# A change to a kernel

A Trainium2 kernel in raw Bass. Each change is traced through the code before it is run; then its result is given, and at the end why.

## The inputs

From the reference program:

~~~python
kernel_name = 'mk_seq_postln_d1_jaxref_r8_9f8425'
~~~

The reference program's inputs, by name, type and shape:

~~~text
L0_attn_hidden_states: float32 [8, 512, 128]
L0_attn_Wq: float32 [128, 512]
L0_attn_Wk: float32 [128, 64]
L0_attn_Wv: float32 [128, 64]
L0_attn_Wo: float32 [256, 128]
L0_ffn_wqkv: float32 [2, 128, 1536]
L0_ffn_q_scale: float32 [2, 64]
L0_ffn_k_scale: float32 [2, 64]
L0_ffn_wo: float32 [2, 512, 128]
L0_ffn_ln_g: float32 [2, 128]
L0_ffn_ln_b: float32 [2, 128]
L0_ffn_w1: float32 [2, 128, 682]
L0_ffn_b1: float32 [2, 682]
L0_ffn_w2: float32 [2, 341, 128]
L0_ffn_b2: float32 [2, 128]
~~~

## The kernel

This version passes the check below. Parts that the changes do not touch are left out, as marked.

~~~python
from collections import namedtuple
from contextlib import ExitStack
import concourse.bass as bass
from concourse import mybir
ALU = mybir.AluOpType
ACT = mybir.ActivationFunctionType
F32 = mybir.dt.float32
F32R = mybir.dt.float32r
BF16 = mybir.dt.bfloat16
I32 = mybir.dt.int32
AX_X = mybir.AxisListType.X
P = 128
B, S, C = 8, 512, 128
TT = S // P
LN_EPS = 1e-5
H, KV, D = 8, 2, 32
G = H // KV
NQK = (H + KV) * D
# ... lines 19 to 22 left out
LAYERS, LH, LD, W = 2, 8, 64, 64
INNER = LH * LD
PAIRS = LH // 2
# ... lines 26 to 33 left out
    def __init__(self, sem, per, lead=1, unit=1):
        self.sem, self.per, self.lead, self.unit = sem, per, lead, unit
    def at(self, n, k):
        return n * (self.per * self.unit) + (self.lead * self.per + k) * self.unit
    def past(self, n, k, back=1):
        return n * (self.per * self.unit) + ((self.lead - back) * self.per + k) * self.unit
class TileSignal(Signal):
    def tile(self, n, t, k):
        return self.at(n, t * (self.per // TT) + k)
class Chain:
    def __init__(self, engine, sig, n, passed=None):
        self.engine, self.sig, self.n, self.count, self.passed = engine, sig, n, 0, passed
# ... lines 46 to 60 left out
def global_attention(nc, io, sems, memory, xtok, xs, ident):
    def sb(name, shape, dt=F32):
        return memory.enter_context(nc.sbuf_tensor(name, shape, dt))
# ... lines 64 to 68 left out
    ps = memory.enter_context(nc.psum_tensor("ps_a", [P, 8, 512], F32))
# ... lines 70 to 105 left out
    rden = sb("a_rden", [P, S])
# ... lines 107 to 180 left out
    def gpsimd(pool, following_part, early):
# ... lines 182 to 196 left out
        def gated(n, g):
# ... lines 198 to 201 left out
            pool.tensor_tensor(og[:, g, :], outs[:], rden[:], ALU.mult).then_inc(og_ready.sem, 1)
# ... lines 203 to 559 left out
    def vector(dve, following_part):
# ... lines 561 to 569 left out
        def rotate(n, p, split):
            dve.wait_ge(head_read.sem, head_read.at(n, PIECE["qkv", TT - 1] + 1))
            heads = qkv[p][:, :, 0:NQK].rearrange("p t (h d) -> p t h d", d=D)
            cos = rope[:, :, 0:1, :].to_broadcast([P, TT, NH, RD])
            sin = rope[:, :, 1:2, :].to_broadcast([P, TT, NH, RD])
            hr = RD // 2
            split.add(dve.tensor_tensor(rot[:, 0], heads[:, :, :, 0:RD], cos, ALU.mult))
            split.add(dve.tensor_tensor(rot[:, 1, :, :, 0:hr], heads[:, :, :, hr:RD], sin[:, :, :, 0:hr], ALU.mult))
            split(dve.tensor_tensor(rot[:, 1, :, :, hr:RD], heads[:, :, :, 0:hr], sin[:, :, :, hr:RD], ALU.mult))
            split.add(dve.tensor_tensor(heads[:, :, :, 0:RD], rot[:, 0], rot[:, 1], ALU.add))
# ... lines 580 to 584 left out
        def low_parts(n, p, split):
            heads = qkv[p][:, :, 0:NQK].rearrange("p t (h d) -> p t h d", d=D)
            split.settle()
            split.add(dve.tensor_tensor(q3[:, :, H:NH, D:2 * D].bitcast(F32R), heads[:, :, H:NH, :],
                                        q3[:, :, H:NH, 0:D], ALU.subtract))
            split.add(dve.tensor_tensor(q3[:, :, 0:H, 2 * D:].bitcast(F32R), heads[:, :, 0:H, :],
                                        q3[:, :, 0:H, 0:D], ALU.subtract))
        def silu(n, p, g, bank):
            dve.wait_ge(head_read.sem, head_read.at(n, PIECE["gate", g] + 1))
            dve.wait_ge(rden_link.sem, rden_link.past(n, 3 * g + 3, 2))
            dve.scalar_tensor_tensor(out=gate[p][:, g, :], in0=tanh[:], scalar=1.0,
                                     in1=ps[:, bank, :], op0=ALU.add, op1=ALU.mult).then_inc(gate_ready.sem, 1)
        def reciprocals(n, chain, g, half, ready=2):
            cols = slice(half * S // 2, (half + 1) * S // 2)
            if half == 0:
                dve.wait_ge(outs_ready.sem, outs_ready.at(n, 2 * g + ready))
                dve.wait_ge(og_ready.sem, og_ready.at(n, g))
            chain.add(dve.reciprocal(rden[:, cols], dens[:, cols]))
        def gates(n, p, chain, g):
            chain.settle()
            chain.add(dve.scalar_tensor_tensor(out=rden[:], in0=rden[:], scalar=0.5, in1=gate[p][:, g, :],
                                               op0=ALU.mult, op1=ALU.mult))
# ... lines 607 to 618 left out
        def normalise(n, norm):
            dve.wait_ge(rstd_link.sem, rstd_link.at(n, 2))
            for t in range(TT):
                norm.add(dve.tensor_scalar(y[:, t, :], y[:, t, :], mv[:, t, 0:1], rstd[:, 1, t:t + 1],
                                           ALU.subtract, ALU.mult))
            norm.settle_apart()
        def batch(n, p, cur, nxt, prev):
# ... lines 626 to 635 left out
            if prev:
                reciprocals(n - 1, rden_chain, 0, 0)
            M(2, 0)
            M(2, 1)
            if prev:
                reciprocals(n - 1, rden_chain, 0, 1)
# ... lines 642 to 656 left out
            if prev:
                reciprocals(n - 1, rden_chain, 1, 0)
                reciprocals(n - 1, rden_chain, 1, 1)
                gates(n - 1, 1 - p, rden_chain, 1)
            M(6, 0)
            M(6, 1)
            if prev:
                residual(n - 1, norm, BANK_OF["projected"])
                statistics(norm)
            if nxt:
                silu(n + 1, 1 - p, 1, BANK_OF["gate", 1])
            M(7, 0)
            if prev:
                normalise(n - 1, norm)
            M(7, 1)
            if prev:
                norm.add(dve.tensor_copy(xtok[:, bass.ds((n - 1) * TT, TT), :], y[:]))
        def head(n, p):
            split = Chain(dve, split_link, n, passed)
            rotate(n, p, split)
            high_parts(n, p, split)
            low_parts(n, p, split)
            for g in range(KV):
                silu(n, p, g, FIRST_BANKS[PIECE["gate", g] % len(FIRST_BANKS)])
        def drain(n, p):
            rden_chain = Chain(dve, rden_link, n, passed)
            norm = Chain(dve, norm_link, n, passed)
            for half in range(2):
                reciprocals(n, rden_chain, 0, half, 1)
            gates(n, p, rden_chain, 0)
            advance(following_part)
            advance(following_part)
            for half in range(2):
                reciprocals(n, rden_chain, 1, half)
            gates(n, p, rden_chain, 1)
            advance(following_part)
            residual(n, norm, HEAD_BANK)
            statistics(norm)
            advance(following_part)
            normalise(n, norm)
            norm.add(dve.tensor_copy(xtok[:, bass.ds(n * TT, TT), :], y[:]))
            for _ in following_part:
                pass
        over_batches(dve, head, batch, drain)
    return Programs(sync, gpsimd, tensor, scalar, vector, {"scores_read": (max_ready.sem, max_ready.at(B - 1, 2 * H)),
                                                           "g0_weighted": (pv_done.sem, pv_done.at(B - 1, TT)),
                                                           "weighted": (pv_done.sem, pv_done.at(B - 1, KV * TT))})
def windowed_ffn(nc, io, sems, memory, early, xtok, xs, ident, last):
    def sb(name, shape, dt=F32):
        return memory.enter_context(nc.sbuf_tensor(name, shape, dt))
    signals = []
    def signal(name, per, lead=1, unit=1):
        s = Signal(sems.enter_context(nc.semaphore(name)), per, lead, unit)
        signals.append(s)
        return s
    def tiled(name, each, unit=1):
        s = TileSignal(sems.enter_context(nc.semaphore(name)), TT * each, 2, unit)
        signals.append(s)
        return s
    ps = memory.enter_context(nc.psum_tensor("ps_b", [P, 8, 512], F32))
    QK_BANK, S_BANK, O_BANK = 0, 2, 4
    BANK = {"k": 5, "out": 5, "p0": 6, "v": 6, "p1": 7, "q": 7}
    H_LAG, QK_LAG, V_LAG, Q_LAG, K_LAG, S_LAG, P_LAG, PV_LAG, OUT_LAG = 0, 0, 0, 1, 2, 2, (4, 3), 4, 5
    SUM_LAG, ROT_LAG, QADD_LAG, KADD_LAG, POW_LAG, MIX_LAG = 1, 0, 1, 2, 2, 2
    MAX_LAG, EXP_LAG, DIV_LAG = 2, 2, 3
    wqkv, wo, qs, xpos, tab, mask, maskb, identb, mhalf = early
    hT = sb("b_hT", [P, TT, P])
    sq = sb("b_sq", [P, 2, 2 * INNER])
    ss = sb("b_ss", [P, TT, 2 * LH])
    rn = sb("b_rn", [P, TT, 2 * LH])
    rc = sb("b_rc", [P, 2, 2, INNER])
    rs = sb("b_rs", [P, 2, 2, INNER])
    qk = sb("b_qk", [P, 2, 2, INNER])
    v = sb("b_v", [P, TT, LH, LD])
    vmix = sb("b_vmix", [P, TT, LH, LD])
    qT = sb("b_qT", [P, 2, PAIRS, P])
    KROW = 960
    kT = sb("b_kT", [P, PAIRS, KROW])
    nmax = sb("b_nmax", [P, 2, LH])
    bias = sb("b_bias", [P, 2, LH])
# ... lines 737 to 743 stand in the diff
    cols = sb("c_cols", [P, NCOLS])
    hn = sb("c_hn", [P, TT, C])
    hg = sb("c_hg", [P, 2, S])
    gelu = sb("c_gelu", [P, HT, S])
    mid = sb("c_mid", [P, HT, S])
    stats = sb("c_stats", [P, TT, 6])
    mv = sb("c_mv", [P, TT, 2])
    rstd = sb("c_rstd", [P, 2, TT])
    fstats = sb("f_stats", [P, TT, 6])
    fmv = sb("f_mv", [P, 2, TT, 2])
    frstd = sb("f_rstd", [P, 2, 3, TT])
    BW, CW = 4, 4
    consts_in = sems.enter_context(nc.semaphore("b_consts_in"))
    consts_set = sems.enter_context(nc.semaphore("b_consts_set"))
    mhalf_set = sems.enter_context(nc.semaphore("b_mhalf_set"))
    consts_cast = sems.enter_context(nc.semaphore("b_consts_cast"))
    passed = sems.enter_context(nc.semaphore("b_passed"))
    bw_loaded = signal("bw_loaded", BW, unit=16)
    cw_loaded = signal("cw_loaded", CW, unit=16)
    tab_ready = signal("tab_ready", 6)
    h_ready = tiled("b_h_ready", 1)
    qk_done = tiled("b_qk_done", 1)
    v_done = tiled("b_v_done", 1)
    sq_ready = tiled("b_sq_ready", 1)
    ss_ready = tiled("b_ss_ready", 1)
    rn_link = tiled("b_rn_link", 2)
    rot_ready = tiled("b_rot_ready", 3)
    q_ready = tiled("b_q_ready", 1)
    k_link = tiled("b_k_link", 2)
    v_ready = tiled("b_v_ready", 1)
    vmix_ready = tiled("b_vmix_ready", 2, unit=16)
    q_turned = tiled("b_q_turned", 1)
    k_turned = tiled("b_k_turned", 1)
    qT_ready = tiled("b_qT_ready", 1)
    kT_ready = tiled("b_kT_ready", 1)
    s_done = tiled("b_s_done", 1)
    max_ready = tiled("b_max_ready", 1)
    bias_ready = tiled("b_bias_ready", 1)
    exp_ready = [tiled(f"b_exp_ready{r}", PAIRS) for r in range(2)]
    rden_ready = tiled("b_rden_ready", 1)
    p_ready = [tiled(f"b_p_ready{r}", 1) for r in range(2)]
    p_turned = [tiled(f"b_p_turned{r}", 1) for r in range(2)]
    pT_ready = [tiled(f"b_pT_ready{r}", 1) for r in range(2)]
    pv_done = tiled("b_pv_done", 1)
    oT_ready = tiled("b_oT_ready", 1)
    wo_done = tiled("b_wo_done", 1)
    x_added = tiled("b_x_added", 2)
    h_turned = signal("c_h_turned", 1)
    ln_link = signal("c_ln_link", 3 * TT)
    ln_rstd = signal("c_ln_rstd", 2)
    hn_turned = signal("c_hn_turned", 1)
    hg_ready = signal("c_hg_ready", 1, lead=2)
    up_done = signal("c_up_done", 2 * HT)
    gelu_ready = signal("c_gelu_ready", HT)
    mid_ready = signal("c_mid_ready", HT)
    down_done = signal("c_down_done", 1)
    x_out = signal("c_x_out", 2, lead=B)
    f_turned = signal("f_turned", 1)
    f_link = signal("f_link", 2 + 2 * TT)
    f_rstd = signal("f_rstd_ready", 4, lead=2)
    f_normed = signal("f_normed", TT, lead=2)
    f_stored = signal("f_stored", 1, unit=16)
    def over_tiles(engine, l, step, between=lambda i: None):
        for i in range(2 * TT):
            step(l * B + i // TT, i // TT, i % TT, lambda lag, i=i: lag <= i)
            between(i)
            if l == 0:
                yield
        with engine.Fori(0, B - 2) as m:
            for t in range(TT):
                step(m + (l * B + 2), m + 2, t, lambda lag: True)
        for i in range(OUT_LAG):
            step(l * B + (B + i // TT), B + i // TT, i % TT, lambda lag, i=i: lag > i)
            between(i - OUT_LAG)
    def back(n, t, lag):
        return n + (t - lag) // TT, (t - lag) % TT
    FIRST_TURN, FIRST_RESULT, SECOND_TURN = 1 - OUT_LAG, 2 - OUT_LAG, 3 - OUT_LAG
    TURN_BANK, NORM_BANK, UP_BANK, OUT_BANKS, DOWN_BANK = 0, 1, 2, (6, 1), 7
    def up_bank(n, i, a):
        return UP_BANK + 2 * ((n * HT + i) % 2) + a
    def up_before(n, i):
        return (n * HT + i - 2) // HT, (n * HT + i - 2) % HT
    def load_attention(sp, l):
        sp.dma_start(wqkv[:], io["wqkv"][l]).then_inc(bw_loaded.sem, 16)
        sp.dma_start(wo[:], io["lwo"][l].rearrange("(a p) c -> p a c", p=P)).then_inc(bw_loaded.sem, 16)
        sp.dma_start(qs[:, 0, :], io["qs"][l:l + 1, :].to_broadcast([P, LD])).then_inc(bw_loaded.sem, 16)
        sp.dma_start(qs[:, 1, :], io["ks"][l:l + 1, :].to_broadcast([P, LD])).then_inc(bw_loaded.sem, 16)
# ... lines 831 to 869 left out
    def prepare(pool):
        pool.memset(mhalf[:], -0.5).then_inc(mhalf_set, 1)
        pool.wait_ge(consts_in, 32)
        for i in range(2):
            for c in range(2):
                pool.tensor_copy(maskb[:, i, c], mask[:, i, c:c + 1, :].to_broadcast([P, PAIRS, P])).then_inc(consts_cast, 1)
        pool.tensor_copy(identb[:], ident[:]).then_inc(consts_cast, 1)
        tables(pool, 0)
    def tables(pool, l):
# ... lines 879 to 881 left out
        for j in range(2):
            s = qs[:, j:j + 1, :].to_broadcast([P, TT, LD])
            pool.tensor_tensor(tab[:, :, j, 0, :], xpos[:, :, j, 0, :], s, ALU.mult).then_inc(tab_ready.sem, 1)
            pool.tensor_tensor(tab[:, :, j, 1, 0:hd], xpos[:, :, j, 1, 0:hd], s[:, :, hd:LD], ALU.mult).then_inc(tab_ready.sem, 1)
            pool.tensor_tensor(tab[:, :, j, 1, hd:LD], xpos[:, :, j, 1, hd:LD], s[:, :, 0:hd], ALU.mult).then_inc(tab_ready.sem, 1)
    def gpsimd(pool):
# ... lines 888 to 897 left out
        def clamp(n, t):
            pool.wait_ge(ss_ready.sem, ss_ready.tile(n, t, 1))
            for r in range(2):
                pool.wait_ge(exp_ready[r].sem, exp_ready[r].tile(n, t - TT, PAIRS))
# ... lines 902 to 917 left out
        def scale_keys(n, t):
            x = qk[:, t % 2, 1, :].rearrange("p (h d) -> p h d", d=LD)
            nrm = rn[:, t, LH:].rearrange("p (h o) -> p h o", o=1).to_broadcast([P, LH, LD])
            pool.wait_ge(rn_link.sem, rn_link.tile(n, t, 2))
            pool.wait_ge(k_link.sem, k_link.tile(n, t, 1))
            pool.tensor_tensor(x, x, nrm, ALU.mult).then_inc(k_link.sem, 1)
        def step(n, b, t, there):
            if there(KADD_LAG):
                add_keys(*back(n, t, KADD_LAG))
            if there(POW_LAG):
                clamp(*back(n, t, POW_LAG))
            if there(H_LAG):
                copy_h(n, b, t)
            if there(POW_LAG):
                norms(*back(n, t, POW_LAG))
            if there(KADD_LAG):
                scale_keys(*back(n, t, KADD_LAG))
            if there(QADD_LAG):
                add_queries(*back(n, t, QADD_LAG))
        def scales(n):
            pool.wait_ge(ln_link.sem, ln_link.at(n, 2 * TT))
            pool.tensor_scalar(rstd[:, 0, :], mv[:, :, 1], LN_EPS, None, ALU.add).then_inc(ln_rstd.sem, 1)
            pool.wait_ge(ln_rstd.sem, ln_rstd.at(n, 1))
            pool.tensor_tensor(rstd[:, 1, :], rstd[:, 0, :], mhalf[:, 0:TT], ALU.pow).then_inc(ln_rstd.sem, 1)
        def final_scales(n):
            r, m = frstd[:, n % 2], fmv[:, n % 2]
            pool.wait_ge(f_link.sem, f_link.at(n, 2 + 2 * TT))
            pool.wait_ge(f_normed.sem, f_normed.at(n - 2, TT))
            pool.sem_inc(passed, 1)
            pool.tensor_scalar(r[:, 0, :], m[:, :, 1], LN_EPS, None, ALU.add).then_inc(f_rstd.sem, 1)
            pool.tensor_scalar(r[:, 2, :], m[:, :, 0], -1.0, None, ALU.mult).then_inc(f_rstd.sem, 1)
            pool.wait_ge(f_rstd.sem, f_rstd.at(n, 1))
            pool.tensor_tensor(r[:, 1, :], r[:, 0, :], mhalf[:, 0:TT], ALU.pow).then_inc(f_rstd.sem, 1)
            pool.wait_ge(f_rstd.sem, f_rstd.at(n, 3))
            pool.tensor_tensor(r[:, 2, :], r[:, 2, :], r[:, 1, :], ALU.mult).then_inc(f_rstd.sem, 1)
        def between(l, i):
            if l == 0 and i == 0:
                clear()
        pool.wait_ge(mhalf_set, 1)
        pool.wait_ge(*last["scores_read"])
        for l in range(LAYERS):
            yield from over_tiles(pool, l, step, lambda i, l=l: between(l, i))
            for b in range(B):
                scales(l * B + b)
                if b == 1 and l < LAYERS - 1:
                    tables(pool, l + 1)
                if l == LAYERS - 1 and b >= 3:
                    final_scales(b - 3)
            if l == LAYERS - 1:
                for b in range(B - 3, B):
                    final_scales(b)
    def tensor(pe):
        pe.wait_ge(consts_cast, 5)
        def x_bank(name):
            return ps[:, BANK[name], :]
        def project_qk(n, t):
            pe.wait_ge(h_ready.sem, h_ready.tile(n, t, 1))
            pe.wait_ge(rot_ready.sem, rot_ready.tile(n, t - 1, 3))
            for j in range(2):
                last = pe.matmul(ps[:, QK_BANK + j, :], hT[:, t, :], wqkv[:, j * INNER:(j + 1) * INNER],
                                 start=True, stop=True)
            last.then_inc(qk_done.sem, 1)
        def project_v(n, t, there):
            if there(P_LAG[0]):
                pe.wait_ge(pT_ready[0].sem, pT_ready[0].tile(n, t + V_LAG - P_LAG[0], 1))
            else:
                pe.wait_ge(v_ready.sem, v_ready.tile(n, t - 1, 1))
            pe.wait_ge(h_ready.sem, h_ready.tile(n, t, 1))
            pe.matmul(x_bank("v"), hT[:, t, :], wqkv[:, 2 * INNER:], start=True, stop=True).then_inc(v_done.sem, 1)
        def turn_q(n, t, there):
            if there(P_LAG[1]):
                pe.wait_ge(pT_ready[1].sem, pT_ready[1].tile(n, t + Q_LAG - P_LAG[1], 1))
            else:
                pe.wait_ge(qT_ready.sem, qT_ready.tile(n, t - 1, 1))
            pe.wait_ge(q_ready.sem, q_ready.tile(n, t, 1))
            for a in range(PAIRS):
                last = pe.transpose(x_bank("q")[:, a * P:(a + 1) * P], qk[:, t % 2, 0, a * P:(a + 1) * P], ident[:])
            last.then_inc(q_turned.sem, 1)
        def turn_k(n, t, there):
            if there(OUT_LAG + 1):
# ... lines 998 to 1003 stand in the diff
            last.then_inc(k_turned.sem, 1)
        def scores(n, t):
            pe.wait_ge(qT_ready.sem, qT_ready.tile(n, t, 1))
            pe.wait_ge(kT_ready.sem, kT_ready.tile(n, t, 1))
            for r in range(2):
                pe.wait_ge(exp_ready[r].sem, exp_ready[r].tile(n, t - 1, PAIRS))
            pe.sem_inc(passed, 1)
            for c in range(2):
                for r in range(2):
                    rows = slice(LD * r, LD * r + LD)
                    pe.matmul(ps[W * c:W * c + W, S_BANK + r, :], identb[rows, rows],
                              maskb[rows, 0 if t == 0 else 1, c].rearrange("p a s -> p (a s)"), start=True, stop=False)
            even, odd = t * W, TT * W + t * W
            before = TT * W + (t - 1) % TT * W
            for a in range(PAIRS):
                for c, other in ((0, before), (1, odd)):
                    for r in range(2):
                        rows = slice(LD * r, LD * r + LD)
                        k = kT[rows, a, even:even + 2 * (other - even)].rearrange("p (x y) -> p x y", x=2)[:, :, 0:W]
                        out = ps[W * c:W * c + W, S_BANK + r, a * P:(a + 1) * P].rearrange("p (x y) -> p x y", x=2)
                        last = pe.matmul(out, qT[rows, t % 2, a, W * c:W * c + W], k, start=False, stop=a == PAIRS - 1)
            last.then_inc(s_done.sem, 1)
        def turn_probs(n, t, r, there):
            if r == 0:
                if there(V_LAG + 1):
                    pe.wait_ge(v_ready.sem, v_ready.tile(n, t + P_LAG[0] - V_LAG - 1, 1))
                else:
                    pe.wait_ge(pT_ready[0].sem, pT_ready[0].tile(n, t - 1, 1))
            else:
                if there(Q_LAG + 1):
                    pe.wait_ge(qT_ready.sem, qT_ready.tile(n, t + P_LAG[1] - Q_LAG - 1, 1))
                else:
                    pe.wait_ge(pT_ready[1].sem, pT_ready[1].tile(n, t - 1, 1))
            pe.wait_ge(p_ready[r].sem, p_ready[r].tile(n, t, 1))
            for a in range(PAIRS):
                last = pe.transpose(x_bank(f"p{r}")[:, a * P:(a + 1) * P], probs[:, t % 2, r * PAIRS + a, :], ident[:])
            last.then_inc(p_turned[r].sem, 1)
        def weighted(n, t):
            for r in range(2):
                pe.wait_ge(pT_ready[r].sem, pT_ready[r].tile(n, t, 1))
            pe.wait_ge(vmix_ready.sem, vmix_ready.tile(n, t, 2))
            pe.wait_ge(oT_ready.sem, oT_ready.tile(n, t - 1, 1))
            for a in range(PAIRS):
                for c, values in ((0, vmix), (1, v)):
                    for r in range(2):
                        last = pe.matmul(ps[LD * r:LD * r + LD, O_BANK, a * P + W * c:a * P + W * c + W],
                                         values[:, t, 2 * a + r, :], pT[:, t % 2, r, a, W * c:W * c + W],
                                         start=True, stop=True)
            last.then_inc(pv_done.sem, 1)
        def out_project(n, t, there):
            if there(K_LAG):
                pe.wait_ge(kT_ready.sem, kT_ready.tile(n, t + OUT_LAG - K_LAG, 1))
            else:
                pe.wait_ge(x_added.sem, x_added.tile(n, t - 1, 2))
            pe.wait_ge(oT_ready.sem, oT_ready.tile(n, t, 1))
            for a in range(PAIRS):
                last = pe.matmul(x_bank("out")[:, 0:P], wo[:, a, :], oT[:, t % 2, a, :], start=(a == 0), stop=(a == PAIRS - 1))
            last.then_inc(wo_done.sem, 1)
        def step(n, b, t, there):
            if there(K_LAG):
                turn_k(*back(n, t, K_LAG), there)
            if there(QK_LAG):
                project_qk(*back(n, t, QK_LAG))
            if there(S_LAG):
                scores(*back(n, t, S_LAG))
            for r in range(2):
                if there(P_LAG[r]):
                    turn_probs(*back(n, t, P_LAG[r]), r, there)
            if there(OUT_LAG):
                out_project(*back(n, t, OUT_LAG), there)
            if there(V_LAG):
                project_v(*back(n, t, V_LAG), there)
            if there(Q_LAG):
                turn_q(*back(n, t, Q_LAG), there)
            if there(PV_LAG):
                weighted(*back(n, t, PV_LAG))
        def turn_h(n, b):
            if b == 0:
                pe.wait_ge(rot_ready.sem, rot_ready.at(n + B - 1, 3 * TT))
            pe.wait_ge(x_added.sem, x_added.at(n, 2 * TT))
            pe.wait_ge(ln_link.sem, ln_link.past(n, 3 * TT))
            pe.sem_inc(passed, 1)
            for t in range(TT):
                last = pe.transpose(ps[:, TURN_BANK, t * P:(t + 1) * P], xs[:, b, t * P:(t + 1) * P], ident[:])
            last.then_inc(h_turned.sem, 1)
        def turn_hn(n, b, final):
            if final and b >= 3:
                pe.wait_ge(f_link.sem, f_link.at(b - 3, 2))
            pe.wait_ge(ln_link.sem, ln_link.at(n, 3 * TT))
            pe.wait_ge(hg_ready.sem, hg_ready.at(n - 1, 1))
            pe.sem_inc(passed, 1)
            for t in range(TT):
                last = pe.transpose(ps[:, NORM_BANK, t * P:(t + 1) * P], hn[:, t, :], ident[:])
            last.then_inc(hn_turned.sem, 1)
        def up(n, b, i):
            m = HSIZE[i]
            pe.wait_ge(hg_ready.sem, hg_ready.at(n, 1))
            if b == 0 and i == 1:
                pe.wait_ge(x_added.sem, x_added.at(n + B - 1, 2 * TT))
            k, j = up_before(n, i)
            if k >= 0:
                pe.wait_ge(mid_ready.sem, mid_ready.at(k, j + 1))
            pe.sem_inc(passed, 1)
            for a in (1, 0):
                pe.matmul(ps[0:m, up_bank(n, i, a), :], w1[:, a * HID + i * P:a * HID + i * P + m], hg[:, n % 2],
                          start=True, stop=True).then_inc(up_done.sem, 1)
        def down(n, i):
            m = HSIZE[i]
            pe.wait_ge(mid_ready.sem, mid_ready.at(n, i + 1))
            if i == 0:
                pe.wait_ge(x_out.sem, x_out.at(n - 1, 2))
                pe.sem_inc(passed, 1)
            last = pe.matmul(ps[:, DOWN_BANK, :], w2[0:m, i, :], mid[0:m, i, :], start=(i == 0), stop=(i == HT - 1))
            if i == HT - 1:
                last.then_inc(down_done.sem, 1)
        def turn_out(n, b):
            pe.wait_ge(x_out.sem, x_out.at(n, 2))
            pe.wait_ge(f_link.sem, f_link.at(b - 1, 2))
            pe.wait_ge(hg_ready.sem, hg_ready.at(min(n + 2, LAYERS * B - 1), 1))
            pe.sem_inc(passed, 1)
            for t in range(TT):
                for r in range(2):
                    half = slice(64 * r, 64 * r + 64)
                    last = pe.transpose(ps[:, OUT_BANKS[r], 64 * t:64 * t + 64],
                                        xs[half, b, r + t * P:r + (t + 1) * P], ident[half, half])
            last.then_inc(f_turned.sem, 1)
        def ffn(n, b, final):
            up(n, b, 0)
            if b > 0:
                down(n - 1, 1)
            up(n, b, 1)
            if b > 0:
                down(n - 1, 2)
            if b + 1 < B:
                turn_hn(n + 1, b + 1, final)
            if b + 2 < B:
                turn_h(n + 2, b + 2)
# ... lines 1141 to 1168 left out
    def scalar(act):
# ... lines 1170 to 1174 left out
        def keep_v(n, t):
            act.wait_ge(v_done.sem, v_done.tile(n, t, 1))
            act.wait_ge(pv_done.sem, pv_done.tile(n, t - TT, 1))
            act.copy(v[:, t].rearrange("p h d -> p (h d)"), ps[:, BANK["v"], :]).then_inc(v_ready.sem, 1)
        def keep_qT(n, t):
            act.wait_ge(q_turned.sem, q_turned.tile(n, t, 1))
            act.wait_ge(s_done.sem, s_done.tile(n, t - 2, 1))
            act.copy(qT[:, t % 2].rearrange("p a q -> p (a q)"), ps[:, BANK["q"], :]).then_inc(qT_ready.sem, 1)
        def keep_kT(n, t):
# ... lines 1184 to 1186 left out
            act.copy(out, ps[:, BANK["k"], :].rearrange("p (a e d) -> p a e d", e=2, d=W)).then_inc(kT_ready.sem, 1)
        def exponentials(n, t, r):
            act.wait_ge(bias_ready.sem, bias_ready.tile(n, t, 1))
            act.wait_ge(p_turned[r].sem, p_turned[r].tile(n, t - 2, 1))
            for a in range(PAIRS):
                e, h = r * PAIRS + a, 2 * a + r
                act.activation(probs[:, t % 2, e, :], ps[:, S_BANK + r, a * P:(a + 1) * P], ACT.Exp,
                               scale=rn[:, t, h:h + 1], bias=bias[:, t % 2, e:e + 1],
                               accum_out=den[:, t % 2, e:e + 1]).then_inc(exp_ready[r].sem, 1)
        def keep_pT(n, t, r):
            act.wait_ge(p_turned[r].sem, p_turned[r].tile(n, t, 1))
            act.wait_ge(pv_done.sem, pv_done.tile(n, t - 2, 1))
            act.copy(pT[:, t % 2, r].rearrange("p a q -> p (a q)"), ps[:, BANK[f"p{r}"], :]).then_inc(pT_ready[r].sem, 1)
# ... lines 1200 to 1203 left out
        def step(n, b, t, there):
            if there(K_LAG):
                keep_kT(*back(n, t, K_LAG))
            if there(Q_LAG + 1):
                keep_qT(*back(n, t, Q_LAG + 1))
            if there(V_LAG + 1):
                keep_v(*back(n, t, V_LAG + 1))
            if there(QK_LAG):
                squares(*back(n, t, QK_LAG))
            if there(PV_LAG + 1):
                keep_oT(*back(n, t, PV_LAG + 1))
            for r in range(2):
                if there(P_LAG[r]):
                    keep_pT(*back(n, t, P_LAG[r]), r)
            if there(EXP_LAG):
                exponentials(*back(n, t, EXP_LAG), 1)
                exponentials(*back(n, t, EXP_LAG), 0)
        def scale_h(n):
            act.wait_ge(hn_turned.sem, hn_turned.at(n, 1))
            act.wait_ge(up_done.sem, up_done.past(n - 1, 2 * HT))
            act.activation(hg[:, n % 2], ps[:, NORM_BANK, :], ACT.Identity, scale=cols[:, LNG:LNG + 1],
                           bias=cols[:, LNB:LNB + 1]).then_inc(hg_ready.sem, 1)
        def gelus(n, i):
            m = HSIZE[i]
            act.wait_ge(up_done.sem, up_done.at(n, 2 * i + 1))
            act.wait_ge(mid_ready.sem, mid_ready.past(n, i + 1))
            act.activation(gelu[0:m, i, :], ps[0:m, up_bank(n, i, 1), :], ACT.Gelu,
                           bias=cols[0:m, B1G + i:B1G + i + 1]).then_inc(gelu_ready.sem, 1)
        def normalise(b):
            act.wait_ge(f_rstd.sem, f_rstd.at(b, 4))
            for t in range(TT):
                x = xtok[:, b * TT + t, :]
                act.activation(x, x, ACT.Identity, scale=frstd[:, b % 2, 1, t:t + 1],
                               bias=frstd[:, b % 2, 2, t:t + 1]).then_inc(f_normed.sem, 1)
        def ffn(n, b, final):
            gelus(n, 0)
            gelus(n, 1)
            if b + 1 < B:
                scale_h(n + 1)
            gelus(n, 2)
            if final and b >= 3:
                normalise(b - 3)
        for l in range(LAYERS):
            n0 = l * B
            yield from over_tiles(act, l, step)
            act.wait_ge(cw_loaded.sem, cw_loaded.at(l, CW))
            scale_h(n0)
            for b in range(B):
                ffn(n0 + b, b, l == LAYERS - 1)
        for b in range(B - 3, B):
            normalise(b)
    def vector(dve):
        def linker(sig, n):
            return Chain(dve, sig, n, passed)
        def rotate(n, t, *parts):
            p, hd = t % 2, LD // 2
            x, c, s = (z.rearrange("p j (h d) -> p j h d", d=LD)
                       for z in (ps[:, QK_BANK:QK_BANK + 2, :], rc[:, p], rs[:, p]))
            cos = tab[:, t, :, 0:1, :].to_broadcast([P, 2, LH, LD])
            sin = tab[:, t, :, 1:2, :].to_broadcast([P, 2, LH, LD])
            dve.wait_ge(sq_ready.sem, sq_ready.tile(n, t, 1))
            dve.wait_ge(k_link.sem, k_link.tile(n, t - 2, 1))
            for part in parts:
                if part == "low":
                    dve.tensor_tensor(s[:, :, :, 0:hd], x[:, :, :, hd:LD], sin[:, :, :, 0:hd], ALU.mult).then_inc(rot_ready.sem, 1)
                elif part == "high":
                    dve.tensor_tensor(s[:, :, :, hd:LD], x[:, :, :, 0:hd], sin[:, :, :, hd:LD], ALU.mult).then_inc(rot_ready.sem, 1)
                else:
                    dve.tensor_tensor(c, x, cos, ALU.mult).then_inc(rot_ready.sem, 1)
        def square_sums(n, t):
            dve.wait_ge(sq_ready.sem, sq_ready.tile(n, t, 1))
            dve.wait_ge(rn_link.sem, rn_link.tile(n, t - TT, 2))
            dve.tensor_reduce(ss[:, t, :], sq[:, t % 2, :].rearrange("p (h d) -> p h d", d=LD), AX_X,
                              ALU.add).then_inc(ss_ready.sem, 1)
        def maxima(n, t):
            dve.wait_ge(s_done.sem, s_done.tile(n, t, 1))
            dve.tensor_reduce(nmax[:, t % 2, :], ps[:, S_BANK:S_BANK + 2, :].rearrange("p r (a s) -> p (r a) s", s=P), AX_X,
                              ALU.max, negate=True).then_inc(max_ready.sem, 1)
        def biases(n, t):
            dve.wait_ge(max_ready.sem, max_ready.tile(n, t, 1))
            dve.wait_ge(rn_link.sem, rn_link.tile(n, t, 2))
            for r in range(2):
                dve.wait_ge(exp_ready[r].sem, exp_ready[r].tile(n, t - 2, PAIRS))
# ... lines 1287 to 1301 stand in the diff
            for r in range(2):
                x = xs[64 * r:64 * r + 64, b, r + t * P:r + (t + 1) * P]
                dve.tensor_tensor(x, ps[64 * r:64 * r + 64, BANK["out"], 0:P], x, ALU.add).then_inc(x_added.sem, 1)
        def step(n, b, t, there):
# ... lines 1306 to 1312 stand in the diff
                maxima(*back(n, t, MAX_LAG))
            if there(ROT_LAG):
                rotate(*back(n, t, ROT_LAG), "low")
            if there(MAX_LAG):
                biases(*back(n, t, MAX_LAG))
            if there(OUT_LAG):
                on, ot = back(n, t, OUT_LAG)
                add_x(on, b + (t - OUT_LAG) // TT, ot)
            if there(ROT_LAG):
                rotate(*back(n, t, ROT_LAG), "whole", "high")
        def statistics(n):
            link = linker(ln_link, n)
            dve.wait_ge(h_turned.sem, h_turned.at(n, 1))
            dve.wait_ge(ln_rstd.sem, ln_rstd.past(n, 2))
            for t in range(TT):
                link.add(dve.bn_stats(stats[:, t, :], ps[:, TURN_BANK, t * C:(t + 1) * C]))
            link.settle_apart()
            for t in range(TT):
                link.add(dve.bn_aggr(mv[:, t, :], stats[:, t, :]))
        def normalise(n):
            dve.wait_ge(ln_rstd.sem, ln_rstd.at(n, 2))
            dve.wait_ge(hn_turned.sem, hn_turned.past(n, 1))
            dve.sem_inc(passed, 1)
            for t in range(TT):
                dve.tensor_scalar(hn[:, t, :], ps[:, TURN_BANK, t * C:(t + 1) * C], mv[:, t, 0:1], rstd[:, 1, t:t + 1],
                                  ALU.subtract, ALU.mult).then_inc(ln_link.sem, 1)
        def gated(n, i):
            m = HSIZE[i]
            dve.wait_ge(gelu_ready.sem, gelu_ready.at(n, i + 1))
            dve.wait_ge(up_done.sem, up_done.at(n, 2 * i + 2))
            dve.wait_ge(down_done.sem, down_done.past(n, 1))
            dve.scalar_tensor_tensor(out=mid[0:m, i, :], in0=ps[0:m, up_bank(n, i, 0), :], scalar=cols[0:m, B1A + i:B1A + i + 1],
                                     in1=gelu[0:m, i, :], op0=ALU.add, op1=ALU.mult).then_inc(mid_ready.sem, 1)
        def put_x(n, b):
            dve.wait_ge(down_done.sem, down_done.at(n, 1))
            dve.wait_ge(h_turned.sem, h_turned.at(n, 1))
            for r in range(2):
                rows = slice(64 * r, 64 * r + 64)
                x = xs[rows, b, r:r + S]
                dve.scalar_tensor_tensor(out=x, in0=ps[rows, DOWN_BANK, :], scalar=cols[rows, B2:B2 + 1], in1=x,
                                         op0=ALU.add, op1=ALU.add).then_inc(x_out.sem, 1)
        def final_statistics(b):
            link = linker(f_link, b)
            x = xtok[:, b * TT:(b + 1) * TT, :]
            dve.wait_ge(f_turned.sem, f_turned.at(b, 1))
            for r in range(2):
                half = x[:, :, 64 * r:64 * r + 64]
                link.add(dve.tensor_tensor(half, ps[:, OUT_BANKS[r], 0:S // 2].rearrange("p (t c) -> p t c", c=64), half, ALU.add))
            link.settle()
            for t in range(TT):
                link.add(dve.bn_stats(fstats[:, t, :], x[:, t, :]))
            link.settle_apart()
            dve.wait_ge(f_rstd.sem, f_rstd.at(b - 2, 4))
            for t in range(TT):
                link.add(dve.bn_aggr(fmv[:, b % 2, t, :], fstats[:, t, :]))
        def ffn(n, b, final):
            if b + 1 < B:
                normalise(n + 1)
            gated(n, 0)
            gated(n, 1)
            if b > 0:
                put_x(n - 1, b - 1)
            if b + 2 < B:
                statistics(n + 2)
            gated(n, 2)
            if final and b > 0:
                final_statistics(b - 1)
        for l in range(LAYERS):
            n0 = l * B
            def between(i):
                if i == FIRST_TURN:
                    statistics(n0)
                if i == FIRST_RESULT:
                    normalise(n0)
                if i == SECOND_TURN:
                    statistics(n0 + 1)
            dve.wait_ge(tab_ready.sem, tab_ready.at(l, 6))
            dve.sem_inc(passed, 1)
            yield from over_tiles(dve, l, step, between)
            for b in range(B):
# ... lines 1393 to 1396 left out
def build(nc, io):
    with ExitStack() as ctx, ExitStack() as sems:
        def sb(name, shape, dt=F32):
            return ctx.enter_context(nc.sbuf_tensor(name, shape, dt))
# ... lines 1401 to 1403 left out
        early = [sb("b_wqkv", [P, 3 * INNER]), sb("b_wo", [P, PAIRS, C]), sb("b_qs", [P, 2, LD]),
                 sb("b_xpos", [P, TT, 2, 2, LD]), sb("b_tab", [P, TT, 2, 2, LD]), sb("b_mask", [P, 2, 2, P]),
                 sb("b_maskb", [P, 2, 2, PAIRS, P], BF16), sb("b_identb", [P, P], BF16), sb("b_mhalf", [P, 2 * LH])]
# ... lines 1407 to 1479 left out
~~~

## The check

Each version is built for the chip and then run in the instruction-level simulator with its race detector on. The run must end, and the outputs must be finite and agree with the reference within bounds. A version can fail by a data race, a semaphore race, a deadlock, NaN or inf, wrong values, a read of memory that it has not written, or a refusal by the build. The simulator fills memory that was never written with NaN and refuses most reads of bytes that still belong to an earlier tile.

## Change 1, to the kernel above

~~~diff
--- before.py
+++ after.py
@@ -737,7 +737,7 @@
     probs = sb("b_probs", [P, 2, LH, P])
     pT = sb("b_pT", [P, 2, 2, PAIRS, P])
     den = sb("b_den", [P, 2, LH])
-    rden = sb("b_rden", [P, 2, LH, 1])
+    rden = ps[:, BANK["k"], P:P + LH].rearrange("p (h o) -> p h o", o=1)
     oT = sb("b_oT", [P, 2, PAIRS, P])
     w1 = sb("c_w1", [P, 2 * HID])
     w2 = sb("c_w2", [P, HT, C])
@@ -998,6 +998,9 @@
                 pe.wait_ge(x_added.sem, x_added.tile(n, t + K_LAG - OUT_LAG - 1, 2))
             else:
                 pe.wait_ge(kT_ready.sem, kT_ready.tile(n, t - 1, 1))
+            if there(DIV_LAG + 1):
+                for r in range(2):
+                    pe.wait_ge(p_ready[r].sem, p_ready[r].tile(n, t + K_LAG - DIV_LAG - 1, 1))
             pe.wait_ge(k_link.sem, k_link.tile(n, t, 2))
             for a in range(PAIRS):
                 last = pe.transpose(x_bank("k")[:, a * P:(a + 1) * P], qk[:, t % 2, 1, a * P:(a + 1) * P], ident[:])
@@ -1287,15 +1290,17 @@
             split = lambda z: z.rearrange("p (r a) -> p r a", a=PAIRS)
             dve.tensor_tensor(split(bias[:, t % 2, :]), split(nmax[:, t % 2, :]),
                               rn[:, t, 0:LH].rearrange("p (a r) -> p r a", r=2), ALU.mult).then_inc(bias_ready.sem, 1)
-        def reciprocals(n, t):
+        def reciprocals(n, t, there):
+            if there(K_LAG):
+                dve.wait_ge(kT_ready.sem, kT_ready.tile(n, t + DIV_LAG - K_LAG, 1))
             for r in range(2):
                 dve.wait_ge(exp_ready[r].sem, exp_ready[r].tile(n, t, PAIRS))
-            dve.reciprocal(rden[:, t % 2, :, 0], den[:, t % 2, :]).then_inc(rden_ready.sem, 1)
+            dve.reciprocal(rden[:, :, 0], den[:, t % 2, :]).then_inc(rden_ready.sem, 1)
         def divide(n, t, r):
             heads = slice(r * PAIRS, (r + 1) * PAIRS)
             x = probs[:, t % 2, heads, :]
             dve.wait_ge(rden_ready.sem, rden_ready.tile(n, t, 1))
-            dve.tensor_tensor(x, x, rden[:, t % 2, heads, :].to_broadcast([P, PAIRS, P]), ALU.mult).then_inc(p_ready[r].sem, 1)
+            dve.tensor_tensor(x, x, rden[:, heads, :].to_broadcast([P, PAIRS, P]), ALU.mult).then_inc(p_ready[r].sem, 1)
         def add_x(n, b, t):
             dve.wait_ge(wo_done.sem, wo_done.tile(n, t, 1))
             dve.wait_ge(h_ready.sem, h_ready.tile(n, min(t + 1, TT - 1), 1))
@@ -1306,7 +1311,7 @@
             if there(SUM_LAG):
                 square_sums(*back(n, t, SUM_LAG))
             if there(DIV_LAG):
-                reciprocals(*back(n, t, DIV_LAG))
+                reciprocals(*back(n, t, DIV_LAG), there)
                 divide(*back(n, t, DIV_LAG), 1)
                 divide(*back(n, t, DIV_LAG), 0)
             if there(MAX_LAG):
~~~

### Trace

1. The hunks in order.
 - `rden` changes from SBUF `[P, 2, LH, 1]` to a view of `ps`, bank `BANK["k"]` = 5, columns 128 to 135, fp32, one copy instead of two.
 - `turn_k` gains waits on `p_ready[0]` and `p_ready[1]` at `tile(n, t + K_LAG - DIV_LAG - 1, 1)`, gated by `there(DIV_LAG + 1)`.
 - `reciprocals` gains a parameter `there` and a wait on `kT_ready` at `t + DIV_LAG - K_LAG`; it writes `rden[:, :, 0]`.
 - `divide` reads `rden[:, heads, :]`, with no parity index.
 - The vector `step` passes `there`.

2. Shape and legality. `ps` and `BANK` are both assigned before the changed line. `ps[:, 5, 128:136]` rearranged with o=1 gives `[P, 8, 1]`. `rden[:, :, 0]` is `[P, 8]`, matching `den[:, t % 2, :]`. `rden[:, heads, :]` is `[P, 4, 1]`, broadcast to `[P, 4, 128]`, matching `x`. The reciprocal writes fp32 into PSUM from VectorE, which is a legal 4-byte write. `divide` has one PSUM input and one SBUF input, within the limit of one PSUM tensor input. Byte offset 512 in the bank is aligned. Closed.

3. Users of bank 5, with s the pipeline step. `BANK` gives "k": 5 and "out": 5.
 - PE `turn_k`, tile s-2, four transposes over columns 0 to 511.
 - ACT `keep_kT`, tile s-2, reads the whole bank.
 - PE `out_project`, tile s-5, writes columns 0 to 127.
 - DVE `add_x`, tile s-5, reads columns 0 to 127.
 - New: DVE `reciprocals`, tile s-3, writes columns 128 to 135. DVE `divide`, tile s-3, r=1 and then r=0, reads them.

4. Can `turn_k` overwrite live reciprocals? In step s+1 it handles tile s-1, and the new index is s-1+2-3-1 = s-3, for both r. That is exactly the tile divided in step s. At i=4 the gate opens, `turn_k` handles tile 2, and the wait is for tile 0, divided at i=3. At i=3 no earlier reciprocal exists. In the tail, `turn_k` runs for i=0 and 1, where `there(4)` is true. Closed by the `p_ready[r]` waits.

5. Can the reciprocal write land before the transposes or during the ACT copy? `reciprocals` of tile s-3 waits for `kT_ready` of tile s-3+1 = s-2, the copy of this step. At i=3 that is tile 1. In the tail at i=2 the wait is absent, but DVE already waited at i=1 for the last tile, and no further `turn_k` exists. Closed.

6. Does the new DVE wait make a cycle? `kT_ready` of tile s-2 needs `turn_k` of tile s-2, the first work of PE in step s. It needs `p_ready` of tile s-4 (DVE step s-1), `x_added` of tile s-6 (DVE step s-1), and `k_link` of tile s-2. The last comes from Pool `scale_keys`, which needs `rn_link` from the sums of tile s-2 (DVE step s-1) and rotation from DVE step s-2. `keep_kT` is first in the ACT step. For s=5: `turn_k` tile 3, `p_ready` tile 1 from DVE step 4, and `x_added` not yet used, since `there(6)` is false. Every need lies in an earlier DVE step. The bodies of `copy_h` and `norms` are left out, so their waits cannot be read; the printed lines show no cycle.

7. Is the write of `reciprocals` apart from `out_project` of step s-1? `turn_k` of step s waits for `x_added` of tile s-6, which is what that `out_project` produced, and the DVE write follows `kT_ready` of tile s-2. At i=2 of the tail, DVE has passed `add_x` of the previous step, which waits for `wo_done`. Closed.

8. Is `out_project` of step s apart from the DVE accesses of step s? The PE order in a step is `turn_k`, `project_qk`, `scores`, `turn_probs` r=0, `turn_probs` r=1, `out_project`. With `P_LAG` = (4, 3), r=0 waits for `p_ready[0]` of tile s-4 and r=1 waits for `p_ready[1]` of tile s-3. The second covers the reciprocal and `divide(..., 1)` of tile s-3. `divide(..., 0)` of tile s-3 is issued after `divide(..., 1)`, and its `p_ready[0]` is not awaited until `turn_k` of step s+1.

9. Do the waits of `out_project` itself cover it? `kT_ready.tile(n, t + OUT_LAG - K_LAG, 1)` is tile s-2, which DVE also awaits before its reciprocal, so it gives no order. `oT_ready` of tile s-5 comes from ACT `keep_oT`, fed by `weighted` of tile s-5, issued by PE in step s-1. Before `keep_oT`, ACT passes `squares` of tile s, fed by `project_qk`, which waits for `rot_ready` of tile s-1, a DVE increment of step s-1. `scores` of tile s-2 waits for `exp_ready` of tile s-3, which precedes the division. `turn_probs` r=1 also waits for `qT_ready` of tile s-2, whose queries were rotated earlier. None follows `divide(..., 0)` of tile s-3.

10. Numbers for the first meeting, i=5. DVE: `reciprocals` tile 2, `divide` tile 2 r=1, then `divide` tile 2 r=0, reading bank 5 columns 128 to 131 on all partitions. PE: `turn_probs` tile 1 r=0, tile 2 r=1 (released by `p_ready[1]` of tile 2), then `out_project` tile 0, writing bank 5 columns 0 to 127 on all partitions. The DVE read and the PE write are unordered. A middle trip has the same pattern, and so does tail i=2 (divide of tile 31, `out_project` of tile 29).

11. Do disjoint columns excuse it? The bytes do not overlap, and `start=True` clears bits, not the data in columns 128 to 135. However, the Trainium skill's page "PSUM — Partial Sum Buffer" says that a TensorE write and a VectorE read in the same bank and 32-partition quadrant collide even at disjoint columns, and that the guard must be by bank and quadrant. All four quadrants are shared here. The suspicion stands.

12. Remaining places. `up` can use bank 5, since `UP_BANK + 2*1 + 1` = 5; its first such use at b=0, i=1 waits for the last `x_added`, which DVE issues after the last division. Dropping the parity copy is safe: DVE writes the next tile's `rden` only after `kT_ready` of a `turn_k` that waited for both divisions. Closed.

13. Weighing. Shapes, values and progress hold on the printed lines. The one fault is `divide(..., 0)` reading bank 5 with nothing ordering it against the `out_project` write to that bank, from i=5 on. Byte values would survive, so a wrong value is not the first expected sign. The forecast is a PSUM bank conflict reported as a data race.

Verdict before the run: it fails with a data race (chance of passing: 10 in 100).

### Result

The version failed with a data race.

~~~text
PsumBankConflict: PSUM bank conflict (core 0): PE WRITE(ps_b) and the earlier DVE READ(ps_b) both use PSUM bank 5, partitions 0-31, and nothing orders them: the earlier instruction is DVE instruction #395 and engine PE is only synchronized with DVE instructions through #394.
Prior Instruction I-9034 : DVE TensorTensor wait:S[b_rden_ready]>=11 out=[dt.float32@b_probs_set:[[2048, 128], [1, 512]]] in=[dt.float32@b_probs_set:[[2048, 128], [1, 512]], dt.float32@ps_b_set+2688:[[4096, 128], [1, 4], [0, 128]]] op=AluOpType.mult  update:S[b_p_ready0]++1
Current Instruction I-3671 :  PE Matmult wait:S[b_oT_ready]>=9 out=[dt.float32@ps_b_set+2560:[[4096, 128], [1, 128]]] in=[dt.float32@b_oT_set:[[1024, 128], [1, 128]], dt.float32@b_wo_set:[[512, 128], [1, 128]]] start_tensor_calc=True stop_tensor_calc=False tile_size=(128, 128) tile_position=(0, 0) 
~~~

## Trying a fix

Steps 8 to 10 found it. DVE #395 is `divide(..., 0)` of tile 2 (`b_rden_ready`>=11, offset 2688), and #394 is `divide(..., 1)`. The PE write at 2560 is `out_project` of tile 0 (`b_oT_ready`>=9). It must await `p_ready[0]` of tile s-3.

~~~diff
--- before.py
+++ after.py
@@ -1059,4 +1059,6 @@
             else:
                 pe.wait_ge(x_added.sem, x_added.tile(n, t - 1, 2))
+            if there(DIV_LAG):
+                pe.wait_ge(p_ready[0].sem, p_ready[0].tile(n, t + OUT_LAG - DIV_LAG, 1))
             pe.wait_ge(oT_ready.sem, oT_ready.tile(n, t, 1))
             for a in range(PAIRS):
~~~

`out_project` of tile s-5 now follows both divisions of tile s-3. `divide(..., 0)` needs only what `divide(..., 1)` already needed, and `turn_probs` awaits that one earlier, so no cycle appears. The gate holds through tail i=2, the last division; counts stay reachable, and the next `p_ready[0]` increment follows a later `turn_k`, except in the tail, where `add_x` orders it. The main risk is a hidden second conflict or a left-out line. Chance of passing: 90 in 100.

The patched version passed the check.

The pass confirms that one wait on `p_ready[0]` in `out_project` closes the conflict, in the simulator only, as the patched version was not run on a chip. It cures the fault and keeps `rden` in PSUM. It gives up the overlap of `out_project` with the r=0 division. "It must await" is too strong: `divide(..., 0)` could instead wait for `wo_done` of tile s-5. Issuing `divide(..., 0)` before `divide(..., 1)` is another candidate, since the `p_ready[1]` wait of `turn_probs` would then cover both divisions. Neither alternative was run.

## Why change 1 failed

The deciding rule is in the message and on the page "PSUM — Partial Sum Buffer" of the Trainium skill: engines are kept apart per bank and quadrant, whatever the columns. Before the change `rden` was in SBUF, so the division never touched bank 5. By that page a chip would be harmed when the two overlap: a collision error and wrong data for the reader. That was not run.

The trace in hindsight. The forecast was right. Steps 8 to 10 decided it, and step 10 named the exact pair. Steps 12 and 8 are too wide at the tail, without harm to the verdict. Step 12 says that each new `rden` write follows the `kT_ready` of a `turn_k` that waited for both divisions, but at tail i=2 `reciprocals` has no such wait and no `turn_k` runs. There `exp_ready` of tile 31 gives the order, since it needs `bias_ready` of tile 31, issued by DVE after the divisions of tile 30. Step 8 names the `turn_k` of step s+1, which does not exist after tail i=1. Step 9 passed through `squares` and `keep_oT`, whose bodies are left out; the message settles that they give no order past #394. Step 13 says that byte values would survive; that does not hold for a chip, where by the page a colliding read mostly returns wrong data even at disjoint columns. Step 6 rested on the unprinted `copy_h` and `norms`; the patched version keeps the `kT_ready` wait in `reciprocals` and ends, so no deadlock comes from it in the simulator. The trace named no second fault, and the run of the patched version showed none.

To carry over. When a small buffer moves into spare columns of a PSUM bank, check each other engine's access to that bank in a shared quadrant against every new read and write, including the last read of a split pair such as r=1 then r=0, because disjoint columns do not excuse a collision.
